# A change to a kernel

A Trainium2 kernel in raw Bass. Each change is traced through the code before it is run; then its result is given, and at the end why.

## The inputs

From the reference program:

~~~python
kernel_name = 'mk_prb_d1_jaxref_r8_5b982f'
~~~

The reference program's inputs, by name, type and shape:

~~~text
L0_attn_x: float32 [2, 512, 512]
L0_attn_wq_w: float32 [512, 512]
L0_attn_wq_b: float32 [512]
L0_attn_wk_w: float32 [16, 512]
L0_attn_wk_b: float32 [16]
L0_attn_wv_w: float32 [16, 512]
L0_attn_wv_b: float32 [16]
L0_attn_wo_w: float32 [512, 512]
L0_attn_wo_b: float32 [512]
L0_ffn_w_gate: float32 [8, 170, 64]
L0_ffn_w_up: float32 [8, 170, 64]
L0_ffn_w_down: float32 [8, 64, 170]
~~~

## The kernel

This version passes the check below. Parts that the changes do not touch are left out, as marked.

~~~python
import numpy as np
import concourse.bass as bass
from concourse import mybir
from contextlib import ExitStack
FP32 = mybir.dt.float32
BF16 = mybir.dt.bfloat16
FP16 = mybir.dt.float16
ALU = mybir.AluOpType
ACT = mybir.ActivationFunctionType
AX = mybir.AxisListType
P = 128
B, T, D = 2, 512, 512
TOK = B * T
NT = TOK // P
TT = T // P
DC = D // P
H, HD = 32, 16
VW = 3 * HD + 1
SW = 64
J, OD, HID = 8, D // 8, 170
F = J * HID
MF = -(-F // P)
FL = F - (MF - 1) * P
GH = 4
NG = B * H // GH
GB = NG // B
GW = GH * T
PAIRS = [(0, 0), (0, 1), (0, 2), (1, 0), (1, 1), (2, 0)]
BANDS = len(PAIRS) * HD
ROWS = BANDS + 2
KV = BANDS + HD
QSLOTS = 4
SLOTS = 4
BLOCKS = [(kc, t) for t in range(TT) for kc in range(t + 1)]
NBLK = len(BLOCKS)
UNITS = [(1, (0, 1, 2, 3), 2), (0, (0, 1, 2, 3), 4), (2, (0, 1), 1), (2, (2, 3), 1), (3, (0, 1), 1), (3, (2, 3), 1)]
NU = len(UNITS)
UNIT_AT = {0: 0, 2: 1, 3: 2, 5: 3, 7: 4, 9: 5}
UNIT_BLOCKS = list(UNIT_AT)
DOWN_AT = (0, 2, 5, 7)
DOWN_TILES = len(DOWN_AT)
OUT_TILES = 2
OUT_AT = {3: [(0, 0)], 4: [(0, 1)], 5: [(0, 2)], 6: [(0, 3)], 7: [(1, 0)], 8: [(1, 1)], 9: [(1, 2), (1, 3)]}
TRANSPOSED_AT, COPIED_AT = (1, 5), (3, 7)
SUMS_AT = [[], [], [(2, 0), (2, 1)], [(2, 2), (2, 3)], [(3, 0)], [(3, 1)], [(3, 2)], [(3, 3), (1, 0)],
           [(1, 1), (1, 2)], [(1, 3), (0, 0), (0, 1), (0, 2), (0, 3)]]
FIRST_SUMS, FIRST_TILE_3, FIRST_LOW_TILES = (min(s for s, sums in enumerate(SUMS_AT) if any(t in tiles for t, _ in sums))
                                             for tiles in ((0, 1, 2, 3), (3,), (0, 1)))
LAST_SUMS = [[(t, h) for sums in SUMS_AT for t, h in sums if t // 2 == u][-1] for u in range(2)]
LAST_BLOCK = [max(s for s, (_, u) in enumerate(BLOCKS) if u == t) for t in range(TT)]
MAXIMA_AT = 2
MAXIMA_BANK = 3
COPIED_AFTER = 1
LOW_DVE = (3, 6)
LOW_AFTER = (2, 4)
LOW_POOL = [s for s in range(NBLK) if s not in LOW_DVE]
EPS = 1e-5
XS = 1024.0
HS = 0.125
PS = 1024.0
MASKED = -1e30
def build(nc, x, wqT, wkvT, woT, bq, bkv, bo, wg, wu, wd, signs, bands, out):
    ctx = ExitStack()
    with ctx:
        def sb(name, shape, dt=FP32):
            return ctx.enter_context(nc.sbuf_tensor(name, shape, dt))
        def sem(name):
            return ctx.enter_context(nc.semaphore(name))
        x_sb = sb("x_sb", [P, NT, D])
        xn = sb("xn", [P, TT, D])
        attnT = xn[:, 0:2, :].rearrange("p s (c q) -> p s c q", c=DC)
        xnT = sb("xnT", [P, DC, TOK])
        mdT = xnT[:].rearrange("p c t -> p (c t)").bitcast(FP16)[:, 0:MF * D].rearrange("p (m n) -> p m n", m=MF)
        attn = xnT[:].rearrange("p c t -> p (c t)").rearrange("p (t n) -> p t n", t=NT)
        xhi = sb("xhi", [P, DC, TOK], FP16)
        xlo = sb("xlo", [P, DC, TOK], FP16)
        wq_sb = sb("wq_sb", [P, DC, D])
        wkv_sb = sb("wkv_sb", [P, DC, KV])
        wo_sb = sb("wo_sb", [P, DC, D])
        bq_sb = sb("bq_sb", [P, DC])
# ... lines 81 to 87 left out
        tern = sb("tern", [P, F], FP16)
        mgu = sb("mgu", [P, 2, DC, F], FP16)
        mg, mu = mgu[:, 0], mgu[:, 1]
        full = mgu[:].rearrange("p w c f -> p (w c f)").bitcast(FP32)[:, 0:NBLK * GH * P].rearrange("p (s n) -> p s n", s=NBLK)
        md = sb("md", [P, DC, F], FP16)
        hbuf = sb("hbuf", [P, 2, MF, TOK], FP16)
        probs = hbuf[:, :, 0:NBLK, :].rearrange("p g n (a c) -> p g n a c", a=2)
        under = hbuf[:, 1].rearrange("p m t -> p (m t)").bitcast(BF16)
        qpart = under[:, 0:12 * T].rearrange("p (r s t) -> p r s t", r=3, s=QSLOTS)
        kpart = under[0:BANDS, 12 * T:15 * T].rearrange("p (r t) -> p r t", r=3)
# ... lines 98 to 120 left out
        fscale = sb("fscale", [P, 1])
# ... lines 122 to 131 left out
        ps = ctx.enter_context(nc.psum_tensor("ps", [P, 8, 512], FP32))
        q_dram = nc.dram_tensor("q_parts", [3, D, TOK], BF16, kind="Internal").ap()
        m_dram = nc.dram_tensor("minus_maxima", [NG, 2 * GH * TT, P], BF16, kind="Internal").ap()
# ... lines 135 to 154 left out
        mdt_ready, down_ready, down_used = sem("mdt_ready"), sem("down_ready"), sem("down_used")
# ... lines 156 to 161 left out
        high_ready, low_ready, plow_ready = sem("high_ready"), sem("low_ready"), sem("plow_ready")
        vchain = sem("vchain")
        rden_ready = sem("rden_ready")
        sums_ready, osum_ready, normed = ([sem(f"{name}{u}") for u in range(2)] for name in ("sums_ready", "osum_ready", "normed"))
        at_ready, attnT_ready, o_ready, y_ready, y_out = (sem("at_ready"), sem("attnT_ready"), sem("o_ready"), sem("y_ready"),
                                                          sem("y_out"))
        block = ctx.enter_context(nc.Block())
        STEPS = [(-1, -1, "md"), (-1, 0, "mrd"), (-1, 1, "mre"), (0, 0, "mres"), (0, 1, "mreswp"), "loop",
                 (6, 0, "mreswp"), (6, 1, "reswpo"), (6, 2, "eswpo"), (6, 3, "swp")]
        LOOPED = (1, 6)
        def group(i, o):
            return 2 * i + o
        @block.sync
        def _(sp):
            x_t = x.rearrange("(n p) d -> p n d", p=P)
            for i in range(2):
                sp.dma_start(x_sb[:, 2 * i:2 * i + 2, :], x_t[:, 2 * i:2 * i + 2, :]).then_inc(x_ld[i], 16)
            sp.dma_start(wq_sb[:], wqT.rearrange("(c p) n -> p c n", p=P)).then_inc(wq_ld, 16)
            for i in range(2, 4):
                sp.dma_start(x_sb[:, 2 * i:2 * i + 2, :], x_t[:, 2 * i:2 * i + 2, :]).then_inc(x_ld[i], 16)
            for i, w in enumerate((wg, wu, wd)):
                sp.dma_start(raw[:, i * F:(i + 1) * F], w).then_inc(raw_ld[i], 16)
# ... lines 184 to 191 left out
            def load_stack(i, o):
                g = group(i, o)
                for r, (part, _) in enumerate(PAIRS):
                    sp.dma_start(
                        qstack[r * HD:(r + 1) * HD, bass.ds((g % SLOTS) * GW, GW)].rearrange("d (h t) -> d h t", h=GH),
                        q_dram[part, bass.ds((g % GB) * GH * HD, GH * HD), bass.ds((g // GB) * T, T)]
                        .rearrange("(h d) t -> d h t", d=HD)).then_inc(stack_ld[o % 2], 16)
            def load_maxima(i, o):
                g = group(i, o)
                sp.wait_ge(mt_read, g + 1)
                sp.dma_start(m_dram[bass.ds(g, 1)].squeeze(0), mrows[:, o % 2, :]).then_inc(mrow_st[o % 2], 16)
                sp.wait_ge(mrow_st[o % 2], 16 * (i + o // 2 + 1))
                sp.dma_start(qstack[BANDS:ROWS, bass.ds((g % SLOTS) * GW, GW)],
                             m_dram[bass.ds(g, 1)].squeeze(0).rearrange("(r s) q -> r (s q)", r=2)).then_inc(mrow_ld[o % 2], 16)
# ... lines 206 to 209 left out
            load_stack(0, 1)
            sp.wait_ge(stack_ld[0], 16 * len(PAIRS))
            load_stack(0, 2)
            sp.wait_ge(stack_ld[1], 16 * len(PAIRS))
            load_stack(0, 3)
            def step(i, o, what, stack):
                if stack:
                    sp.wait_ge(cols_ready, NBLK * (group(i, o) + 1))
                    load_stack(i, o + 4)
                if "r" in what:
                    load_maxima(i, o + 2)
            for st in STEPS:
                if st == "loop":
                    with sp.Fori(*LOOPED) as i:
                        for o in range(2):
                            step(i, o, "mreswp", True)
                else:
                    step(*st, st[0] == 0)
            out_t = out.rearrange("(n p) d -> p n d", p=P)
            for t in range(NT):
                sp.wait_ge(y_ready, t + 1)
                sp.dma_start(out_t[:, t, :], x_sb[:, t, :]).then_inc(y_out, 16)
            sp.wait_ge(y_out, 16 * NT)
        @block.gpsimd
        def _(pool):
            for m in (identf, ident16, identb, maskq, maskk):
                nc.gpsimd.memset(m[:], 0.0).then_inc(filled, 1)
            nc.gpsimd.memset(ones[:], 1.0).then_inc(filled, 1)
            nc.gpsimd.memset(half[:], -0.5).then_inc(filled, 1)
            nc.gpsimd.memset(v_sb[:, :, VW - 1:VW], 1.0).then_inc(filled, 1)
            pool.wait_ge(filled, 8)
            nc.gpsimd.memset(kstack[BANDS:ROWS, :], 1.0).then_inc(filled, 1)
            pool.wait_ge(filled, 9)
            for m in (identf, ident16, identb):
# ... lines 244 to 249 left out
            def rsqrt(b):
                pool.wait_ge(vare_ready, b + 1)
                t = slice(b * TT, (b + 1) * TT)
                nc.gpsimd.tensor_tensor(rstd[:, t], vare[:, t], half[:, t], ALU.pow).then_inc(rstd_ready, 1)
            def q_rest(u):
                s = u % 2
                pool.wait_ge(qf_ready, u + 1)
                pool.wait_ge(q1_ready, u + 1)
                if u >= 2:
                    pool.wait_ge(q2_ready, u - 1)
                    pool.wait_ge(q3_ready, u - 1)
                nc.gpsimd.tensor_tensor(qr[:, s, :], qf[:, s, :], qpart[:, 0, u % QSLOTS, :], ALU.subtract).then_inc(qr_ready, 1)
            def q_third(u):
                pool.wait_ge(qr_ready, u + 1)
                pool.wait_ge(q2_ready, u + 1)
                nc.gpsimd.tensor_tensor(qpart[:, 2, u % QSLOTS, :], qr[:, u % 2, :], qpart[:, 1, u % QSLOTS, :],
                                        ALU.subtract).then_inc(q3_ready, 1)
            def k_rest(b):
                pool.wait_ge(k1_ready, b + 1)
                nc.gpsimd.tensor_tensor(kr, kf, kpart[:, 0, :], ALU.subtract).then_inc(kr_ready, 1)
            def k_third(b):
                pool.wait_ge(kr_ready, b + 1)
                pool.wait_ge(k2_ready, b + 1)
                nc.gpsimd.tensor_tensor(kpart[:, 2, :], kr, kpart[:, 1, :], ALU.subtract).then_inc(k3_ready, 1)
            def k_bands(b):
                pool.wait_ge(kband_ready, 3 * (b + 1))
                nc.gpsimd.tensor_tensor(kband[:, 0, :], kband[:, 0, :], kband[:, 1, :], ALU.add).then_inc(ksum_ready, 1)
                pool.wait_ge(ksum_ready, b + 1)
                nc.gpsimd.tensor_tensor(kstack[0:BANDS, b * T:(b + 1) * T], kband[:, 0, :], kband[:, 2, :],
                                        ALU.add).then_inc(kstack_ready, 1)
# ... lines 280 to 306 left out
            def hidden_low(m, b, rows):
                n = 2 * m + b
                pool.wait_ge(hid_ready, n + 1)
                pool.wait_ge(hhi_ready, n + 1)
                cols = slice(b * T, (b + 1) * T)
                nc.gpsimd.tensor_tensor(hbuf[0:rows, 1, bass.ds(m, 1), cols].squeeze(1), hid[0:rows, b, :],
                                        hbuf[0:rows, 0, bass.ds(m, 1), cols].squeeze(1), ALU.subtract).then_inc(hlo_ready, 1)
            for s in range(QSLOTS):
                pool.wait_ge(q_out[s], 16 * B * DC // QSLOTS)
# ... lines 316 to 320 left out
            def step(i, o, what):
                if "e" not in what:
                    return
                e, par = group(i, o + 1), (o + 1) % 2
                for s in LOW_POOL:
                    pool.wait_ge(high_ready, NBLK * e + s + 1)
                    nc.gpsimd.tensor_tensor(probs[:, par, s, 1, :], full[:, s, :], probs[:, par, s, 0, :],
                                            ALU.subtract).then_inc(plow_ready, 1)
            for st in STEPS:
                if st == "loop":
                    with pool.Fori(*LOOPED) as i:
                        for o in range(2):
                            step(i, o, "mreswp")
                else:
                    step(*st)
        @block.scalar
        def _(act):
# ... lines 338 to 343 left out
            def q_first(u):
                s = u % QSLOTS
                act.wait_ge(q_ready, u + 1)
                if u >= QSLOTS:
                    act.wait_ge(q_out[s], 16 * (u // QSLOTS))
                nc.scalar.activation(qpart[:, 0, s, :], ps[:, 2 + u % DC, :], ACT.Identity,
                                     bias=bq_sb[:, u % DC:u % DC + 1]).then_inc(q1_ready, 1)
            def q_second(u):
                act.wait_ge(qr_ready, u + 1)
                nc.scalar.activation(qpart[:, 1, u % QSLOTS, :], qr[:, u % 2, :], ACT.Copy).then_inc(q2_ready, 1)
            def k_first(b):
                act.wait_ge(k_ready, b + 1)
                if b:
                    act.wait_ge(kstack_ready, b)
                    act.wait_ge(v_ready, b)
                nc.scalar.activation(kvf, ps[0:KV, 6, :], ACT.Identity, bias=bkv_sb[:, 0:1]).then_inc(kf_ready, 1)
                act.wait_ge(kf_ready, b + 1)
                nc.scalar.activation(kpart[:, 0, :], kf, ACT.Copy).then_inc(k1_ready, 1)
            def k_second(b):
                act.wait_ge(kr_ready, b + 1)
                nc.scalar.activation(kpart[:, 1, :], kr, ACT.Copy).then_inc(k2_ready, 1)
            def k_masked(b):
                act.wait_ge(k2_ready, b + 1)
                act.wait_ge(k3_ready, b + 1)
                for r in range(3):
                    nc.scalar.activation(kband[:, r, :], kpart[:, r, :], ACT.Copy,
                                         scale=bands_sb[:, r:r + 1]).then_inc(kband_ready, 1)
# ... lines 371 to 400 left out
            def hidden(m, b, rows):
                n = 2 * m + b
                cols = slice(b * T, (b + 1) * T)
                act.wait_ge(gate_ready, n + 1)
                nc.scalar.activation(sig[0:rows, b, :], ps[0:rows, 2 * b, :], ACT.Sigmoid,
                                     scale=gscale[0:rows, 0:1]).then_inc(sig_ready, 1)
                act.wait_ge(hid_ready, n + 1)
                nc.scalar.activation(hbuf[0:rows, 0, bass.ds(m, 1), cols].squeeze(1), hid[0:rows, b, :],
                                     ACT.Copy).then_inc(hhi_ready, 1)
# ... lines 410 to 419 left out
            def copy_transposed(t):
                act.wait_ge(at_ready, t + 1)
                if t >= 2:
                    act.wait_ge(o_ready, t - 1)
                nc.scalar.activation(attnT[:, t % 2], ps[:, t % 2, :].rearrange("p (c q) -> p c q", c=DC),
                                     ACT.Copy).then_inc(attnT_ready, 1)
            def step(i, o, what):
                if "e" not in what:
                    return
                e, par = group(i, o + 1), (o + 1) % 2
                for s in range(NBLK + 1):
                    if "o" in what and s in COPIED_AT:
                        copy_transposed(OUT_TILES * (o - 1) + COPIED_AT.index(s))
                    if s < NBLK:
                        act.wait_ge(cols_ready, NBLK * e + s + 1)
                        if s == 0 and "w" in what:
                            act.wait_ge(sums_ready[0], e - 1)
                        if "s" in what:
                            if s in LOW_DVE:
                                act.wait_ge(low_ready, len(LOW_DVE) * (e - 1) + LOW_DVE.index(s) + 1)
                            else:
                                act.wait_ge(plow_ready, len(LOW_POOL) * (e - 1) + LOW_POOL.index(s) + 1)
                        nc.scalar.activation(full[:, s, :], ps[:, 4 + s % 2, :], ACT.Exp,
                                             scale=float(HD) ** -0.5).then_inc(exp_ready, 1)
                    if s:
                        h = s - 1
                        act.wait_ge(exp_ready, NBLK * e + h + 1)
                        nc.scalar.activation(probs[:, par, h, 0, :], full[:, h, :], ACT.Copy).then_inc(high_ready, 1)
            for st in STEPS:
                if st == "loop":
                    with act.Fori(*LOOPED) as i:
                        for o in range(2):
                            step(i, o, "mreswp")
                else:
                    step(*st)
            for t in range(OUT_TILES * 2, NT):
                copy_transposed(t)
        @block.vector
        def _(dve):
            def statistics(b):
                for n in range(b * TT, (b + 1) * TT):
                    dve.wait_ge(x_ld[n // 2], 16)
                    nc.vector.bn_stats(stats[:, n, :], x_sb[:, n, :]).then_inc(stats_done, 1)
                for n in range(b * TT, (b + 1) * TT):
                    dve.wait_ge(stats_done, n + 1)
                    nc.vector.bn_aggr(mv[:, n, :], stats[:, n, :]).then_inc(mv_done, 1)
                dve.wait_ge(mv_done, (b + 1) * TT)
                t = slice(b * TT, (b + 1) * TT)
                nc.vector.tensor_scalar(vare[:, t], mv[:, t, 1], EPS, None, ALU.add).then_inc(vare_ready, 1)
            def normalise(b):
                dve.wait_ge(rstd_ready, b + 1)
                for n in range(b * TT, (b + 1) * TT):
                    if b:
                        dve.wait_ge(xt_ready, n - TT + 1)
                    nc.vector.tensor_scalar(xn[:, n % TT, :], x_sb[:, n, :], mv[:, n, 0:1], rstd[:, n:n + 1],
                                            ALU.subtract, ALU.mult).then_inc(xn_ready, 1)
            def x_low(b):
                dve.wait_ge(xnT_ready, (b + 1) * TT)
                dve.wait_ge(xhi_ready, (b + 1) * TT)
                t = slice(b * T, (b + 1) * T)
                for c in range(DC):
                    last = nc.vector.scalar_tensor_tensor(out=xlo[:, c, t], in0=xnT[:, c, t], scalar=XS,
                                                          in1=xhi[:, c, t], op0=ALU.mult, op1=ALU.subtract)
                last.then_inc(xlo_ready, 1)
            def q_full(u):
                s = u % 2
                dve.wait_ge(q1_ready, u + 1)
                if u >= 2:
                    dve.wait_ge(qr_ready, u - 1)
                nc.vector.tensor_scalar(qf[:, s, :], ps[:, 2 + u % DC, :], bq_sb[:, u % DC:u % DC + 1], None,
                                        ALU.add).then_inc(qf_ready, 1)
            vlinks = [0]
            def vlink(ins):
                vlinks[0] += 1
                ins.then_inc(vchain, 1)
                dve.wait_ge(vchain, vlinks[0])
            def v_parts(b):
                dve.wait_ge(v_ready, b + 1)
                vp = v_sb[:, b * TT:(b + 1) * TT, 0:3 * HD].rearrange("p t (r d) -> p r t d", r=3)
                vlink(nc.vector.tensor_copy(vf[:].rearrange("p t d -> p (t d)"), ps[:, 7, 0:TT * HD]))
                vlink(nc.vector.tensor_copy(vp[:, 0], vf[:]))
                vlink(nc.vector.tensor_tensor(vr[:], vf[:], vp[:, 0], ALU.subtract))
                vlink(nc.vector.tensor_copy(vp[:, 1], vr[:]))
                nc.vector.tensor_tensor(vp[:, 2], vr[:], vp[:, 1], ALU.subtract).then_inc(vsb_ready, 1)
            def ternary(w):
                cols = slice(w * F, (w + 1) * F)
                if w:
                    dve.wait_ge(built, DC * w)
                nc.vector.tensor_scalar(neg[:], raw[:, cols], nthr[:, w:w + 1], None, ALU.is_lt).then_inc(neg_done, 1)
                dve.wait_ge(neg_done, w + 1)
                nc.vector.scalar_tensor_tensor(out=tern[:], in0=raw[:, cols], scalar=thr[:, w:w + 1], in1=neg[:],
                                               op0=ALU.is_gt, op1=ALU.subtract).then_inc(tern_done, 1)
                dve.wait_ge(tern_done, w + 1)
            def expand(c, kind, dst):
                for k in range(J):
                    j = (2 * c) ^ k
                    last = nc.vector.tensor_scalar(dst[:, c, k * HID:(k + 1) * HID], tern[:, j * HID:(j + 1) * HID],
                                                   signs_sb[:, kind, c, k:k + 1], None, ALU.mult)
                last.then_inc(built, 1)
# ... lines 519 to 561 left out
            def hidden(m, b, rows, first=False):
                n = 2 * m + b
                dve.wait_ge(sig_ready, n + 1)
                nc.vector.scalar_tensor_tensor(out=gated[0:rows, b, :], in0=ps[0:rows, 2 * b, :], scalar=HS / (XS * XS),
                                               in1=sig[0:rows, b, :], op0=ALU.mult, op1=ALU.mult).then_inc(gated_ready, 1)
                dve.wait_ge(gated_ready, n + 1)
                dve.wait_ge(up_ready, n + 1)
                if not first:
                    dve.wait_ge(hlo_ready, n - 1)
                nc.vector.tensor_tensor(hid[0:rows, b, :], ps[0:rows, 2 * b + 1, :], gated[0:rows, b, :],
                                        ALU.mult).then_inc(hid_ready, 1)
            for b in range(B):
                hidden(0, b, P, first=True)
# ... lines 575 to 582 left out
            for m in range(1, MF, 2):
                dve.wait_ge(mdt_ready, m + 1)
                nc.vector.tensor_copy(mdT[:, m, :], ps[:, 4 + m % 4, 0:D // 2].bitcast(FP16)).then_inc(mdT_ready[1], 1)
            dve.wait_ge(xb_ready, 1)
            def add_down(tile):
                dve.wait_ge(down_ready, tile + 1)
                nc.vector.scalar_tensor_tensor(out=x_sb[:, tile, :], in0=ps[:, 6 + tile % 2, :], scalar=fscale[:, 0:1],
                                               in1=x_sb[:, tile, :], op0=ALU.mult, op1=ALU.add).then_inc(down_used, 1)
            def add_output(t):
                dve.wait_ge(o_ready, t + 1)
                nc.vector.tensor_tensor(x_sb[:, t, :], ps[:, 2 + t % 2, :], x_sb[:, t, :], ALU.add).then_inc(y_ready, 1)
            def combine(i, o, u):
                g, t = group(i, o), slice(2 * u, 2 * u + 2)
                dve.wait_ge(sums_ready[u], g + 1)
                sums = ps[:, 6 + u, :].rearrange("p (s e) -> p s e", e=SW)
                nc.vector.reciprocal(rden[:, t].rearrange("p t h -> p (t h)"), sums[:, :, VW - 1]).then_inc(rden_ready, 1)
                nc.vector.tensor_reduce(osum[:, t].rearrange("p t h d -> p (t h) d"),
                                        sums[:, :, 0:3 * HD].rearrange("p s (r d) -> p s d r", r=3),
                                        axis=AX.X, op=ALU.add).then_inc(osum_ready[u], 1)
            def attention(i, o, u):
                g, t = group(i, o), slice(2 * u, 2 * u + 2)
                dve.wait_ge(osum_ready[u], g + 1)
                dst = attn[:, bass.ds((g // GB) * TT + 2 * u, 2), bass.ds((g % GB) * GH * HD, GH * HD)]
                nc.vector.tensor_tensor(dst.rearrange("p t (h d) -> p t h d", h=GH), osum[:, t],
                                        rden[:, t].unsqueeze(3).to_broadcast([P, 2, GH, HD]), ALU.mult).then_inc(normed[u], 1)
            def step(i, o, what):
                def maxima(n):
                    if "m" not in what:
                        return
                    g, par = group(i, o + 3), (o + 3) % 2
                    t, heads, per = UNITS[n]
                    keys = (t + 1) * P
                    banks = slice(2 * (n % 2), 2 * (n % 2) + len(heads) // per)
                    dve.wait_ge(rows_ready, NU * g + n + 1)
                    if t < 2:
                        src = ps[:, banks, 0:per * keys].rearrange("p b (h k) -> p (b h) k", h=per)
                    else:
                        src = ps[:, banks, 0:keys]
                    nc.vector.tensor_reduce(negm[:, par, heads[0]:heads[-1] + 1, t], src, axis=AX.X, op=ALU.max,
                                            negate=True).then_inc(rows_used, 1)
                def low(n):
                    if "e" not in what:
                        return
                    e, par, s = group(i, o + 1), (o + 1) % 2, LOW_DVE[n]
                    dve.wait_ge(high_ready, NBLK * e + s + 1)
                    nc.vector.tensor_tensor(probs[:, par, s, 1, :], full[:, s, :], probs[:, par, s, 0, :],
                                            ALU.subtract).then_inc(low_ready, 1)
                def columns():
                    if "r" not in what:
                        return
                    g, par = group(i, o + 2), o % 2
                    dve.wait_ge(mt_ready, g + 1)
                    if "s" in what:
                        dve.wait_ge(mrow_st[par], 16 * (i + o // 2 + 1))
                    nc.vector.tensor_copy(mrows[:, par, :], ps[0:2 * GH * TT, MAXIMA_BANK, 0:P // 2].bitcast(BF16)).then_inc(mt_read, 1)
                for n in range(NU):
                    for s in range(UNIT_BLOCKS[n - 1] + 1 if n else 0, UNIT_BLOCKS[n] + 1):
                        if "d" in what and s in DOWN_AT:
                            add_down(DOWN_TILES * (o + 1) + DOWN_AT.index(s))
                    maxima(n)
                    if n == 0 and "p" in what:
                        combine(i, o - 1, 0)
                    if n == 1 and "p" in what:
                        attention(i, o - 1, 0)
                    if n == COPIED_AFTER:
                        columns()
                    if n in LOW_AFTER:
                        low(LOW_AFTER.index(n))
                    if n == 4 and "s" in what:
                        combine(i, o, 1)
                    if n == 5 and "s" in what:
                        attention(i, o, 1)
                if "o" in what:
                    for tile in range(OUT_TILES):
                        add_output(OUT_TILES * (o - 1) + tile)
                if "m" in what:
                    g, par = group(i, o + 3), (o + 3) % 2
                    dve.wait_ge(rows_used, NU * (g + 1))
                    if "e" in what:
                        dve.wait_ge(mt_ready, g - 1)
                    flat, shift = negm[:, par].rearrange("p h t -> p (h t)"), float(np.log(PS)) * HD ** 0.5
                    nc.vector.tensor_scalar(mparts[:, par, 0, :], flat, shift, None, ALU.add).then_inc(m1_ready, 1)
                    dve.wait_ge(m1_ready, g + 1)
                    nc.vector.scalar_tensor_tensor(out=mparts[:, par, 1, :], in0=flat, scalar=shift, in1=mparts[:, par, 0, :],
                                                   op0=ALU.add, op1=ALU.subtract).then_inc(mparts_ready, 1)
            for st in STEPS:
                if st == "loop":
                    with dve.Fori(*LOOPED) as i:
                        for o in range(2):
                            step(i, o, "mreswp")
                else:
                    step(*st)
            combine(*STEPS[-1][0:2], 0)
# ... lines 676 to 679 left out
        def _(pe):
            pe.wait_ge(consts, 5)
            def transposes(n):
                pe.wait_ge(xn_ready, n + 1)
                if n >= 2:
                    pe.wait_ge(xnT_ready, n - 1)
                    pe.wait_ge(xhi_ready, n - 1)
                for c in range(DC):
                    last = nc.tensor.transpose(ps[:, n % 2, c * P:(c + 1) * P], xn[:, n % TT, c * P:(c + 1) * P], identf[:])
                last.then_inc(xt_ready, 1)
            def project_q(u):
                b, m = u // DC, u % DC
                if b:
                    pe.wait_ge(q1_ready, m + 1)
                    pe.wait_ge(qf_ready, m + 1)
                for c in range(DC):
                    last = nc.tensor.matmul(ps[:, 2 + m, :], wq_sb[:, c, m * P:(m + 1) * P], xnT[:, c, b * T:(b + 1) * T],
                                            start=c == 0, stop=c == DC - 1)
                last.then_inc(q_ready, 1)
            def project_kv(b):
                if b:
                    pe.wait_ge(kf_ready, b)
                for c in range(DC):
                    last = nc.tensor.matmul(ps[0:KV, 6, :], wkv_sb[:, c, :], xnT[:, c, b * T:(b + 1) * T],
                                            start=c == 0, stop=c == DC - 1)
                last.then_inc(k_ready, 1)
            def transpose_v(b):
                pe.wait_ge(kf_ready, b + 1)
                if b:
                    pe.wait_ge(vsb_ready, b)
                else:
                    pe.wait_ge(total_read, 1)
                for i in range(TT):
                    last = nc.tensor.transpose(ps[:, 7, i * HD:(i + 1) * HD], kvf[BANDS:KV, i * P:(i + 1) * P],
                                               identf[BANDS:KV, BANDS:KV])
                last.then_inc(v_ready, 1)
# ... lines 716 to 765 left out
            for m in range(MF):
# ... lines 767 to 769 left out
                for c in range(DC):
                    last = nc.tensor.transpose(ps[0:rows, 4 + m % 4, c * P // 2:(c + 1) * P // 2].bitcast(FP16),
                                               md[:, c, m * P:m * P + rows], ident16[:])
                last.then_inc(mdt_ready, 1)
            pe.wait_ge(mdT_ready[0], -(-MF // 2))
            pe.wait_ge(mdT_ready[1], MF // 2)
            pe.wait_ge(hlo_ready, 2 * MF)
            pe.wait_ge(hhi_ready, 2 * MF)
            def down(tile):
                if tile >= 2:
                    pe.wait_ge(down_used, tile - 1)
                for m in range(MF):
                    rows = P if m < MF - 1 else FL
                    for h in range(2):
                        last = nc.tensor.matmul(ps[:, 6 + tile % 2, :], hbuf[0:rows, h, m, tile * P:(tile + 1) * P], mdT[0:rows, m, :],
                                                start=m == 0 and h == 0, stop=m == MF - 1 and h == 1)
                last.then_inc(down_ready, 1)
            pe.wait_ge(kstack_ready, B)
            def attention_transposes(t):
                if t >= 2:
                    pe.wait_ge(attnT_ready, t - 1)
                for c in range(DC):
                    last = nc.tensor.transpose(ps[:, t % 2, c * P:(c + 1) * P], attn[:, t, c * P:(c + 1) * P], identf[:])
                last.then_inc(at_ready, 1)
            def project_out(t, chunks=range(DC)):
                if chunks[0] == 0:
                    pe.wait_ge(attnT_ready, t + 1)
                    if t >= 2:
                        pe.wait_ge(y_ready, t - 1)
                for c in chunks:
                    last = nc.tensor.matmul(ps[:, 2 + t % 2, :], attnT[:, t % 2, c, :], wo_sb[:, c, :],
                                            start=c == 0, stop=c == DC - 1, skip_group_check=True)
                if chunks[-1] == DC - 1:
                    last.then_inc(o_ready, 1)
            def step(i, o, what):
                for s, (kc, t) in enumerate(BLOCKS):
                    if "d" in what and s in DOWN_AT:
                        down(DOWN_TILES * (o + 1) + DOWN_AT.index(s))
                    if "o" in what and s in TRANSPOSED_AT:
                        tile = OUT_TILES * (o - 1) + TRANSPOSED_AT.index(s)
                        if tile == 0:
                            pe.wait_ge(rows_used, NU * NG)
                            pe.wait_ge(normed[0], GB)
                            pe.wait_ge(normed[1], GB)
                        attention_transposes(tile)
                    for k, c in OUT_AT.get(s, []) if "o" in what else []:
# ... lines 816 to 844 left out
                    if "r" in what and s == MAXIMA_AT:
# ... lines 846 to 849 left out
                        nc.tensor.transpose(ps[0:2 * GH * TT, MAXIMA_BANK, 0:P // 2].bitcast(BF16),
                                            mparts[:, par].rearrange("p a s -> p (a s)"), identb[:]).then_inc(mt_ready, 1)
                    if "e" in what:
                        g = group(i, o + 1)
                        if s == 0:
                            pe.wait_ge(mrow_ld[(o + 1) % 2], 16 * (i + (o + 1) // 2 + 1))
                        if "s" in what or s >= 2:
                            pe.wait_ge(exp_ready, NBLK * g + s - 1)
                        qs = qstack[:, bass.ds((g % SLOTS) * GW, GW)].rearrange("r (h q) -> r h q", h=GH)
                        cols = ps[:, 4 + s % 2, :].rearrange("p (h q) -> p h q", h=GH)
# ... lines 860 to 862 left out
                        nc.tensor.matmul(cols, kstack[:, bass.ds((g // GB) * T + kc * P, P)], qs[:, :, t * P:(t + 1) * P],
                                         start=kc != t, stop=True).then_inc(cols_ready, 1)
                    if "s" in what:
                        g, par = group(i, o), o % 2
                        if s == FIRST_SUMS and "w" not in what:
                            pe.wait_ge(down_used, NT)
                        if s == FIRST_SUMS and "w" in what:
                            pe.wait_ge(normed[1], g)
                        for bound, upto in ((FIRST_SUMS, LAST_BLOCK[2]), (FIRST_TILE_3, NBLK - 1)):
                            if s == bound:
                                pe.wait_ge(low_ready, len(LOW_DVE) * g + sum(b <= upto for b in LOW_DVE))
                                pe.wait_ge(plow_ready, len(LOW_POOL) * g + sum(b <= upto for b in LOW_POOL))
                                pe.wait_ge(high_ready, NBLK * g + upto + 1)
                        if s == FIRST_LOW_TILES and "w" in what:
                            pe.wait_ge(normed[0], g)
                        for qt, h in SUMS_AT[s]:
                            for kt in range(qt + 1):
                                for a in range(2):
                                    last = nc.tensor.matmul(
                                        ps[:, 6 + qt // 2, ((qt % 2) * GH + h) * SW:((qt % 2) * GH + h) * SW + VW],
                                        probs[:, par, BLOCKS.index((kt, qt)), a, h * P:(h + 1) * P],
                                        v_sb[:, bass.ds((g // GB) * TT + kt, 1), :].squeeze(1),
                                        start=kt == 0 and a == 0, stop=kt == qt and a == 1)
                            if (qt, h) in LAST_SUMS:
                                last.then_inc(sums_ready[qt // 2], 1)
            for st in STEPS:
                if st == "loop":
                    with pe.Fori(*LOOPED) as i:
                        for o in range(2):
                            step(i, o, "mreswp")
                else:
                    step(*st)
            pe.wait_ge(normed[0], NG)
            pe.wait_ge(normed[1], NG)
            attention_transposes(TT)
            for t in range(TT, NT):
# ... lines 899 to 901 left out
def octonion_signs():
    s = np.zeros((J, J, J), np.float32)
    s[0, 0, 0] = 1.0
    for i in range(1, J):
        s[0, i, i] = s[i, 0, i] = 1.0
        s[i, i, 0] = -1.0
    for a, b, c in [(1, 2, 3), (1, 4, 5), (1, 7, 6), (2, 4, 6), (2, 5, 7), (3, 4, 7), (3, 6, 5)]:
        for p, q, r in ((a, b, c), (b, c, a), (c, a, b)):
            s[p, q, r], s[q, p, r] = 1.0, -1.0
    return s
def slots(w, component_last):
    w = w.transpose(0, 2, 1) if component_last else w
    halves = [w[[j ^ h for j in range(J)]].transpose(1, 0, 2).reshape(OD, F) for h in range(2)]
    return np.ascontiguousarray(np.concatenate(halves, 0))
def kernel(**inputs):
# ... lines 917 to 947 left out
    args = [nc.dram_tensor(k, v.shape, mybir.dt.from_np(v.dtype), kind="ExternalInput").ap() for k, v in arrays.items()]
    out = nc.dram_tensor("out", (TOK, D), FP32, kind="ExternalOutput").ap()
# ... lines 950 to 953 left out
~~~

## The check

Each version is built for the chip and then run in the instruction-level simulator with its race detector on. The run must end, and the outputs must be finite and agree with the reference within bounds. A version can fail by a data race, a semaphore race, a deadlock, NaN or inf, wrong values, a read of memory that it has not written, or a refusal by the build. The simulator fills memory that was never written with NaN and refuses most reads of bytes that still belong to an earlier tile.

## Change 1, to the kernel above

~~~diff
--- before.py
+++ after.py
@@ -36,14 +36,15 @@
 UNITS = [(1, (0, 1, 2, 3), 2), (0, (0, 1, 2, 3), 4), (2, (0, 1), 1), (2, (2, 3), 1), (3, (0, 1), 1), (3, (2, 3), 1)]
 NU = len(UNITS)
 UNIT_AT = {0: 0, 2: 1, 3: 2, 5: 3, 7: 4, 9: 5}
-UNIT_BLOCKS = list(UNIT_AT)
-DOWN_AT = (0, 2, 5, 7)
-DOWN_TILES = len(DOWN_AT)
+DOWN_BANK = 7
+DOWN_WHOLE = {1: (0, 2), 2: (2, 3), 3: (3, 5), 4: (5, 6), 5: (6, 7), 6: (7, 8), 7: (8, 9), 8: (9, 10), 9: (10, MF)}
+DOWN_HALF = [{2: (0, 1), 5: (1, 2), 6: (2, 4), 8: (4, 5), 9: (5, 6)}, {1: (6, 7), 3: (7, 8), 5: (8, 9), 6: (9, 10), 8: (10, MF)}]
 OUT_TILES = 2
 OUT_AT = {3: [(0, 0)], 4: [(0, 1)], 5: [(0, 2)], 6: [(0, 3)], 7: [(1, 0)], 8: [(1, 1)], 9: [(1, 2), (1, 3)]}
 TRANSPOSED_AT, COPIED_AT = (1, 5), (3, 7)
-SUMS_AT = [[], [], [(2, 0), (2, 1)], [(2, 2), (2, 3)], [(3, 0)], [(3, 1)], [(3, 2)], [(3, 3), (1, 0)],
-           [(1, 1), (1, 2)], [(1, 3), (0, 0), (0, 1), (0, 2), (0, 3)]]
+HELD = 5
+SUMS_AT = [[], [], [(2, 0), (2, 1), (2, 2)], [(2, 3), (3, 0)], [(3, 1), (3, 2)], [(3, 3)], [], [(1, 0), (1, 1)],
+           [(1, 2), (1, 3)], [(0, 0), (0, 1), (0, 2), (0, 3)]]
 FIRST_SUMS, FIRST_TILE_3, FIRST_LOW_TILES = (min(s for s, sums in enumerate(SUMS_AT) if any(t in tiles for t, _ in sums))
                                              for tiles in ((0, 1, 2, 3), (3,), (0, 1)))
 LAST_SUMS = [[(t, h) for sums in SUMS_AT for t, h in sums if t // 2 == u][-1] for u in range(2)]
@@ -67,14 +68,16 @@
         def sem(name):
             return ctx.enter_context(nc.semaphore(name))
         x_sb = sb("x_sb", [P, NT, D])
-        xn = sb("xn", [P, TT, D])
-        attnT = xn[:, 0:2, :].rearrange("p s (c q) -> p s c q", c=DC)
+        work = sb("work", [P, 2, TT, D])
+        xn, wq_sb = work[:, 0], work[:, 1]
+        flat_work = work[:].rearrange("p a t n -> p (a t n)")
+        attnT = flat_work[:, 0:2 * D].rearrange("p (s c q) -> p s c q", s=2, c=DC)
+        full = flat_work[:, 2 * D:(2 + HELD) * D].rearrange("p (s n) -> p s n", s=HELD)
         xnT = sb("xnT", [P, DC, TOK])
-        mdT = xnT[:].rearrange("p c t -> p (c t)").bitcast(FP16)[:, 0:MF * D].rearrange("p (m n) -> p m n", m=MF)
         attn = xnT[:].rearrange("p c t -> p (c t)").rearrange("p (t n) -> p t n", t=NT)
-        xhi = sb("xhi", [P, DC, TOK], FP16)
-        xlo = sb("xlo", [P, DC, TOK], FP16)
-        wq_sb = sb("wq_sb", [P, DC, D])
+        mdT = sb("mdT", [P, MF, D], FP16)
+        xhl = sb("xhl", [P, 2, DC, TOK], FP16)
+        xhi, xlo = xhl[:, 0], xhl[:, 1]
         wkv_sb = sb("wkv_sb", [P, DC, KV])
         wo_sb = sb("wo_sb", [P, DC, D])
         bq_sb = sb("bq_sb", [P, DC])
@@ -88,10 +91,12 @@
         tern = sb("tern", [P, F], FP16)
         mgu = sb("mgu", [P, 2, DC, F], FP16)
         mg, mu = mgu[:, 0], mgu[:, 1]
-        full = mgu[:].rearrange("p w c f -> p (w c f)").bitcast(FP32)[:, 0:NBLK * GH * P].rearrange("p (s n) -> p s n", s=NBLK)
         md = sb("md", [P, DC, F], FP16)
+        pairs = mgu[:].rearrange("p w c f -> p (w c f)")[:, 0:2 * NBLK * GH * P].rearrange("p (a s n) -> p a s n", a=2, s=NBLK)
+        highs = md[:].rearrange("p c f -> p (c f)")[:, 0:NBLK * GH * P].rearrange("p (s n) -> p s n", s=NBLK)
+        lows = xhl[:].rearrange("p a c t -> p (a c t)")[:, 0:NBLK * GH * P].rearrange("p (s n) -> p s n", s=NBLK)
+        probs = [[pairs[:, 0], pairs[:, 1]], [highs, lows]]
         hbuf = sb("hbuf", [P, 2, MF, TOK], FP16)
-        probs = hbuf[:, :, 0:NBLK, :].rearrange("p g n (a c) -> p g n a c", a=2)
         under = hbuf[:, 1].rearrange("p m t -> p (m t)").bitcast(BF16)
         qpart = under[:, 0:12 * T].rearrange("p (r s t) -> p r s t", r=3, s=QSLOTS)
         kpart = under[0:BANDS, 12 * T:15 * T].rearrange("p (r t) -> p r t", r=3)
@@ -166,7 +171,7 @@
         at_ready, attnT_ready, o_ready, y_ready, y_out = (sem("at_ready"), sem("attnT_ready"), sem("o_ready"), sem("y_ready"),
                                                           sem("y_out"))
         block = ctx.enter_context(nc.Block())
-        STEPS = [(-1, -1, "md"), (-1, 0, "mrd"), (-1, 1, "mre"), (0, 0, "mres"), (0, 1, "mreswp"), "loop",
+        STEPS = [(-1, -1, "mD"), (-1, 0, "mrD"), (-1, 1, "mreD"), (0, 0, "mres"), (0, 1, "mreswp"), "loop",
                  (6, 0, "mreswp"), (6, 1, "reswpo"), (6, 2, "eswpo"), (6, 3, "swp")]
         LOOPED = (1, 6)
         def group(i, o):
@@ -222,7 +227,7 @@
                 if st == "loop":
                     with sp.Fori(*LOOPED) as i:
                         for o in range(2):
-                            step(i, o, "mreswp", True)
+                            step(i, o, "mreswpd", True)
                 else:
                     step(*st, st[0] == 0)
             out_t = out.rearrange("(n p) d -> p n d", p=P)
@@ -324,13 +329,13 @@
                 e, par = group(i, o + 1), (o + 1) % 2
                 for s in LOW_POOL:
                     pool.wait_ge(high_ready, NBLK * e + s + 1)
-                    nc.gpsimd.tensor_tensor(probs[:, par, s, 1, :], full[:, s, :], probs[:, par, s, 0, :],
+                    nc.gpsimd.tensor_tensor(probs[par][1][:, s, :], full[:, s % HELD, :], probs[par][0][:, s, :],
                                             ALU.subtract).then_inc(plow_ready, 1)
             for st in STEPS:
                 if st == "loop":
                     with pool.Fori(*LOOPED) as i:
                         for o in range(2):
-                            step(i, o, "mreswp")
+                            step(i, o, "mreswpd")
                 else:
                     step(*st)
         @block.scalar
@@ -434,22 +439,23 @@
                         act.wait_ge(cols_ready, NBLK * e + s + 1)
                         if s == 0 and "w" in what:
                             act.wait_ge(sums_ready[0], e - 1)
-                        if "s" in what:
-                            if s in LOW_DVE:
-                                act.wait_ge(low_ready, len(LOW_DVE) * (e - 1) + LOW_DVE.index(s) + 1)
+                        if s >= HELD or "s" in what:
+                            back, ge = (s - HELD, e) if s >= HELD else (s - HELD + NBLK, e - 1)
+                            if back in LOW_DVE:
+                                act.wait_ge(low_ready, len(LOW_DVE) * ge + LOW_DVE.index(back) + 1)
                             else:
-                                act.wait_ge(plow_ready, len(LOW_POOL) * (e - 1) + LOW_POOL.index(s) + 1)
-                        nc.scalar.activation(full[:, s, :], ps[:, 4 + s % 2, :], ACT.Exp,
+                                act.wait_ge(plow_ready, len(LOW_POOL) * ge + LOW_POOL.index(back) + 1)
+                        nc.scalar.activation(full[:, s % HELD, :], ps[:, 4 + s % 2, :], ACT.Exp,
                                              scale=float(HD) ** -0.5).then_inc(exp_ready, 1)
                     if s:
                         h = s - 1
                         act.wait_ge(exp_ready, NBLK * e + h + 1)
-                        nc.scalar.activation(probs[:, par, h, 0, :], full[:, h, :], ACT.Copy).then_inc(high_ready, 1)
+                        nc.scalar.activation(probs[par][0][:, h, :], full[:, h % HELD, :], ACT.Copy).then_inc(high_ready, 1)
             for st in STEPS:
                 if st == "loop":
                     with act.Fori(*LOOPED) as i:
                         for o in range(2):
-                            step(i, o, "mreswp")
+                            step(i, o, "mreswpd")
                 else:
                     step(*st)
             for t in range(OUT_TILES * 2, NT):
@@ -584,17 +590,23 @@
                 dve.wait_ge(mdt_ready, m + 1)
                 nc.vector.tensor_copy(mdT[:, m, :], ps[:, 4 + m % 4, 0:D // 2].bitcast(FP16)).then_inc(mdT_ready[1], 1)
             dve.wait_ge(xb_ready, 1)
-            def add_down(tile):
+            def add_down(i, o, what):
+                if "D" in what:
+                    tile, row = o + 1, x_sb[:, o + 1, :]
+                elif "d" in what and o == 1:
+                    tile, row = i + 2, x_sb[:, bass.ds(i + 2, 1), :].squeeze(1)
+                else:
+                    return
                 dve.wait_ge(down_ready, tile + 1)
-                nc.vector.scalar_tensor_tensor(out=x_sb[:, tile, :], in0=ps[:, 6 + tile % 2, :], scalar=fscale[:, 0:1],
-                                               in1=x_sb[:, tile, :], op0=ALU.mult, op1=ALU.add).then_inc(down_used, 1)
+                nc.vector.scalar_tensor_tensor(out=row, in0=ps[:, DOWN_BANK, :], scalar=fscale[:, 0:1], in1=row,
+                                               op0=ALU.mult, op1=ALU.add).then_inc(down_used, 1)
             def add_output(t):
                 dve.wait_ge(o_ready, t + 1)
                 nc.vector.tensor_tensor(x_sb[:, t, :], ps[:, 2 + t % 2, :], x_sb[:, t, :], ALU.add).then_inc(y_ready, 1)
             def combine(i, o, u):
                 g, t = group(i, o), slice(2 * u, 2 * u + 2)
                 dve.wait_ge(sums_ready[u], g + 1)
-                sums = ps[:, 6 + u, :].rearrange("p (s e) -> p s e", e=SW)
+                sums = ps[:, 6, :].rearrange("p (s e) -> p s e", e=SW)
                 nc.vector.reciprocal(rden[:, t].rearrange("p t h -> p (t h)"), sums[:, :, VW - 1]).then_inc(rden_ready, 1)
                 nc.vector.tensor_reduce(osum[:, t].rearrange("p t h d -> p (t h) d"),
                                         sums[:, :, 0:3 * HD].rearrange("p s (r d) -> p s d r", r=3),
@@ -625,7 +637,7 @@
                         return
                     e, par, s = group(i, o + 1), (o + 1) % 2, LOW_DVE[n]
                     dve.wait_ge(high_ready, NBLK * e + s + 1)
-                    nc.vector.tensor_tensor(probs[:, par, s, 1, :], full[:, s, :], probs[:, par, s, 0, :],
+                    nc.vector.tensor_tensor(probs[par][1][:, s, :], full[:, s % HELD, :], probs[par][0][:, s, :],
                                             ALU.subtract).then_inc(low_ready, 1)
                 def columns():
                     if "r" not in what:
@@ -636,9 +648,6 @@
                         dve.wait_ge(mrow_st[par], 16 * (i + o // 2 + 1))
                     nc.vector.tensor_copy(mrows[:, par, :], ps[0:2 * GH * TT, MAXIMA_BANK, 0:P // 2].bitcast(BF16)).then_inc(mt_read, 1)
                 for n in range(NU):
-                    for s in range(UNIT_BLOCKS[n - 1] + 1 if n else 0, UNIT_BLOCKS[n] + 1):
-                        if "d" in what and s in DOWN_AT:
-                            add_down(DOWN_TILES * (o + 1) + DOWN_AT.index(s))
                     maxima(n)
                     if n == 0 and "p" in what:
                         combine(i, o - 1, 0)
@@ -652,6 +661,7 @@
                         combine(i, o, 1)
                     if n == 5 and "s" in what:
                         attention(i, o, 1)
+                add_down(i, o, what)
                 if "o" in what:
                     for tile in range(OUT_TILES):
                         add_output(OUT_TILES * (o - 1) + tile)
@@ -669,7 +679,7 @@
                 if st == "loop":
                     with dve.Fori(*LOOPED) as i:
                         for o in range(2):
-                            step(i, o, "mreswp")
+                            step(i, o, "mreswpd")
                 else:
                     step(*st)
             combine(*STEPS[-1][0:2], 0)
@@ -775,15 +785,26 @@
             pe.wait_ge(mdT_ready[1], MF // 2)
             pe.wait_ge(hlo_ready, 2 * MF)
             pe.wait_ge(hhi_ready, 2 * MF)
-            def down(tile):
-                if tile >= 2:
-                    pe.wait_ge(down_used, tile - 1)
-                for m in range(MF):
+            def down(i, o, what, s):
+                if "D" in what:
+                    tile, pieces = o + 1, DOWN_WHOLE
+                elif "d" in what:
+                    tile, pieces = i + 2, DOWN_HALF[o]
+                else:
+                    return
+                if s not in pieces:
+                    return
+                first, end = pieces[s]
+                if first == 0 and ("d" in what or tile):
+                    pe.wait_ge(down_used, tile)
+                cols = slice(tile * P, (tile + 1) * P) if "D" in what else bass.ds(tile * P, P)
+                for m in range(first, end):
                     rows = P if m < MF - 1 else FL
                     for h in range(2):
-                        last = nc.tensor.matmul(ps[:, 6 + tile % 2, :], hbuf[0:rows, h, m, tile * P:(tile + 1) * P], mdT[0:rows, m, :],
-                                                start=m == 0 and h == 0, stop=m == MF - 1 and h == 1)
-                last.then_inc(down_ready, 1)
+                        last = nc.tensor.matmul(ps[:, DOWN_BANK, :], hbuf[0:rows, h, m, cols], mdT[0:rows, m, :],
+                                                start=m == 0 and h == 0, stop=m == MF - 1 and h == 1, skip_group_check=True)
+                if end == MF:
+                    last.then_inc(down_ready, 1)
             pe.wait_ge(kstack_ready, B)
             def attention_transposes(t):
                 if t >= 2:
@@ -803,8 +824,7 @@
                     last.then_inc(o_ready, 1)
             def step(i, o, what):
                 for s, (kc, t) in enumerate(BLOCKS):
-                    if "d" in what and s in DOWN_AT:
-                        down(DOWN_TILES * (o + 1) + DOWN_AT.index(s))
+                    down(i, o, what, s)
                     if "o" in what and s in TRANSPOSED_AT:
                         tile = OUT_TILES * (o - 1) + TRANSPOSED_AT.index(s)
                         if tile == 0:
@@ -864,23 +884,21 @@
                                          start=kc != t, stop=True).then_inc(cols_ready, 1)
                     if "s" in what:
                         g, par = group(i, o), o % 2
-                        if s == FIRST_SUMS and "w" not in what:
-                            pe.wait_ge(down_used, NT)
                         if s == FIRST_SUMS and "w" in what:
-                            pe.wait_ge(normed[1], g)
+                            pe.wait_ge(normed[0], g)
                         for bound, upto in ((FIRST_SUMS, LAST_BLOCK[2]), (FIRST_TILE_3, NBLK - 1)):
                             if s == bound:
                                 pe.wait_ge(low_ready, len(LOW_DVE) * g + sum(b <= upto for b in LOW_DVE))
                                 pe.wait_ge(plow_ready, len(LOW_POOL) * g + sum(b <= upto for b in LOW_POOL))
                                 pe.wait_ge(high_ready, NBLK * g + upto + 1)
-                        if s == FIRST_LOW_TILES and "w" in what:
-                            pe.wait_ge(normed[0], g)
+                        if s == FIRST_LOW_TILES:
+                            pe.wait_ge(normed[1], g + 1)
                         for qt, h in SUMS_AT[s]:
                             for kt in range(qt + 1):
                                 for a in range(2):
                                     last = nc.tensor.matmul(
-                                        ps[:, 6 + qt // 2, ((qt % 2) * GH + h) * SW:((qt % 2) * GH + h) * SW + VW],
-                                        probs[:, par, BLOCKS.index((kt, qt)), a, h * P:(h + 1) * P],
+                                        ps[:, 6, ((qt % 2) * GH + h) * SW:((qt % 2) * GH + h) * SW + VW],
+                                        probs[par][a][:, BLOCKS.index((kt, qt)), h * P:(h + 1) * P],
                                         v_sb[:, bass.ds((g // GB) * TT + kt, 1), :].squeeze(1),
                                         start=kt == 0 and a == 0, stop=kt == qt and a == 1)
                             if (qt, h) in LAST_SUMS:
@@ -889,7 +907,7 @@
                 if st == "loop":
                     with pe.Fori(*LOOPED) as i:
                         for o in range(2):
-                            step(i, o, "mreswp")
+                            step(i, o, "mreswpd")
                 else:
                     step(*st)
             pe.wait_ge(normed[0], NG)
~~~

### Trace

1. The diff, in order.
- Constants: `UNIT_BLOCKS`, `DOWN_AT`, `DOWN_TILES` go. `DOWN_BANK = 7`, `DOWN_WHOLE`, `DOWN_HALF`, `HELD = 5` come. `SUMS_AT` is redistributed. `UNIT_AT` stays.
- SBUF: `xn` and `wq_sb` become halves of `work`. `attnT` and a five-slot `full` lie in `flat_work`. `mdT` gets its own tensor. `xhi` and `xlo` merge into `xhl`.
- `probs` moves from `hbuf` to `mgu` (parity 0) and to `md` and `xhl` (parity 1).
- `STEPS` uses "D" for three steps; the loop string gains "d" on all engines.
- Pool, ACT and DVE low and high parts: new `probs` indexing and `s % HELD`. ACT gets a slot-reuse wait.
- DVE: `add_down` once per step, reading bank 7; `combine` reads bank 6 for both halves.
- PE: `down` in pieces into bank 7; sums all into bank 6. `down_used >= NT` is removed, the `normed` waits are exchanged and one becomes `g + 1`.

2. Sizes of views. `flat_work` has 2*4*512 = 4096 fp32 and `full` ends at 7*512 = 3584. `pairs` takes 10240 of 10880 fp16 in `mgu`. `highs` takes 5120 of 5440 in `md`; `lows` takes 5120 of 8192 in `xhl`. All fit. Growth is `mdT`, 11*512*2 = 11264 bytes per partition; the allocations in lines 81 to 87 and 98 to 131 are partly left out, so the total cannot be formed.

3. Are old contents dead when the new views are first written? The first "e" step is (-1, 1), with e = 0 and parity 0. ACT waits `cols_ready` before writing `full`, and the PE increments it after the projections, the gate and up matmuls and the md transposes. The Trainium skill's TensorE page says matmuls start and complete in program order, so reads of `xn`, `wq_sb`, `mgu`, `md` and `xhl` have ended. `hbuf` is no longer overwritten, so late `down` tiles still find it. `attn` in `xnT` no longer covers `mdT`. Closed.

4. `full` with five slots. For e = 0, s = 5, `back` = 0 and ACT waits `plow_ready >= 1`. At s = 8, `back` = 3, and ACT waits `low_ready >= 1`, which DVE gives after unit 2. For e = 1, s = 1, `back` = 6 of group 0, `low_ready >= 2`, given after unit 4 of the earlier step. The high copy of the old block precedes on ACT, and each low part waits on that copy's `high_ready`. Slot reuse is covered.

5. `probs` reuse. Group e overwrites parity of group e-2. ACT at s = 0 waits `sums_ready[0] >= e - 1`. The last sums of group e-2 are the low tiles at s = 9, counted as e-1. Closed.

6. Down tiles. Steps (-1, -1), (-1, 0), (-1, 1) give tiles 0, 1, 2; loop i = 1..5 gives 3..7. `DOWN_WHOLE` covers m 0 to 11 in order. `DOWN_HALF[0]` covers 0 to 6 and `DOWN_HALF[1]` covers 6 to 11. Only m = 0, h = 0 has `start`, and nothing else printed writes bank 7 in the steps. Tile 1 waits `down_used >= 1`, tile 3 waits 3, tile 7 waits 7. DVE adds at o + 1 and at i + 2 when o is 1, after `down_ready >= tile + 1`. Before tile 0, the waits on both `mdT_ready` semaphores cover the transposes in bank 7. Counts agree.

7. Bank 6 shared by both halves. A slot is `((qt % 2) * GH + h) * SW`, so tiles 2 and 0 use the same columns, 3 and 1 likewise. New `SUMS_AT` puts tiles 2 and 3 at s = 2 to 5, tiles 0 and 1 at s = 7 to 9. So `FIRST_SUMS` = 2, `FIRST_TILE_3` = 3, `FIRST_LOW_TILES` = 7. `LAST_SUMS[1]` = (3, 3), raised at s = 5.

8. First guard: at s = 2 with "w", `pe.wait_ge(normed[0], g)`. DVE meets it with `combine(i, o - 1, 0)` at n = 0 and `attention(i, o - 1, 0)` at n = 1, after `maxima(1)`. Unit 1 belongs to block 2 by `UNIT_AT = {0: 0, 2: 1, ...}`. The score lines 816 to 844 are left out, but stand before the `"s" in what` part of the same block, so unit 1 is issued before this wait. No cycle here.

9. Second guard: `if s == FIRST_LOW_TILES: pe.wait_ge(normed[1], g + 1)`, at s = 7 of the same group. Which instruction raises `normed[1]` to g + 1? Only `attention(i, o, 1)`, at `if n == 5 and "s" in what`. In that trip of the DVE loop `maxima(n)` stands first.

10. Step (0, 0), "mres", by hand. g = 0 for sums; maxima handle group(0, 3) = 3.
- PE, s = 5: tile 3 is finished, `sums_ready[1]` = 1. At s = 7 unit 4 is issued, then the block 7 columns, then PE stops at `normed[1] >= 1`, now 0.
- DVE, n = 4: `maxima(4)` passes with unit 4. `low(1)` waits for block 6 of group 1, which ACT can deliver. `combine(0, 0, 1)` finds `sums_ready[1] >= 1`.
- DVE, n = 5: `maxima(5)` executes `dve.wait_ge(rows_ready, NU * g + n + 1)` = 6*3 + 6 = 24. Unit 5 belongs to block 9 (`9: 5`). The PE queue is held at block 7.
- `attention(0, 0, 1)` lies behind that wait on DVE, so `normed[1]` stays 0.
PE waits for DVE and DVE for PE.

11. Could unit 5 be issued earlier in the left-out lines? The removed DVE loop ran block indices up to `UNIT_BLOCKS[n]`, that is 9 for n = 5, before `maxima(5)`, which agrees with `UNIT_AT` as block to unit. `UNIT_AT` itself has not moved. Could another path raise `normed[1]`? `attention` is its only printed incrementer, and the earlier steps have neither "s" nor "p". Before the change the same-group wait did not exist: `normed[1] >= g` at s = 2 asked for the previous group only.

12. Does anything fail sooner? Steps (-1, -1) to (-1, 1) contain no sums, and steps 4 and 6 found their waits satisfied. The space sum stays open.

13. The forecast is a deadlock in step (0, 0): PE at block 7 on `normed[1] >= 1`, DVE in `maxima(5)` on `rows_ready >= 24`. It holds on every schedule, since both queues run in program order. What remains uncertain is the hidden placement of unit 5 and the unseen space total.

Verdict before the run: it deadlocks (chance of passing: 6 in 100).

### Result

The version deadlocked.

~~~text
DeadlockException: Deadlock detected!
simulate(): machine quiescent with 53 timeline(s) still parked — deadlock:
  core 0 I-144: parked on SemWait { wait: SyncWait { sync_type: semaphore, id: 176, ant_name: Some("cols_ready"), wait_mode: sem_ge_imm, wait_value: Some(20), wait_reg: None }, receive_overhead_ns: 0 }
  core 0 I-1783: parked on SemWait { wait: SyncWait { sync_type: semaphore, id: 170, ant_name: Some("rows_ready"), wait_mode: sem_ge_imm, wait_value: Some(24), wait_reg: None }, receive_overhead_ns: 7 }
  core 0 I-2798: parked on SemWait { wait: SyncWait { sync_type: semaphore, id: 188, ant_name: Some("normed1"), wait_mode: sem_ge_imm, wait_value: Some(1), wait_reg: None }, receive_overhead_ns: 29 }
[cut]
~~~

## Why change 1 failed

Another version passed the same check. Against the failing version:

~~~diff
--- before.py
+++ after.py
@@ -651,15 +651,13 @@
                     maxima(n)
                     if n == 0 and "p" in what:
                         combine(i, o - 1, 0)
-                    if n == 1 and "p" in what:
                         attention(i, o - 1, 0)
                     if n == COPIED_AFTER:
                         columns()
                     if n in LOW_AFTER:
                         low(LOW_AFTER.index(n))
-                    if n == 4 and "s" in what:
+                    if n == 3 and "s" in what:
                         combine(i, o, 1)
-                    if n == 5 and "s" in what:
                         attention(i, o, 1)
                 add_down(i, o, what)
                 if "o" in what:
~~~

The two banks for the sums become one, bank 6, so tiles 0 and 1 must wait until tiles 2 and 3 of the same group have been read. PE now does this with `pe.wait_ge(normed[1], g + 1)` at block 7 (`FIRST_LOW_TILES`). The only increment of `normed[1]` is `attention(i, o, 1)`, placed at `n == 5`, behind `maxima(5)` on DVE. In step (0, 0) that maxima needs `rows_ready` 6 * 3 + 5 + 1 = 24, and unit 5 belongs to block 9 (`UNIT_AT`), which PE has not reached. So PE waits for `normed1` 1 and DVE for `rows_ready` 24, both in the message. The wait for `cols_ready` 20 fits SP's wait in step (0, 1), NBLK * (1 + 1), before `load_stack(0, 5)`; with PE held at block 7 the count stays at 18, so it cannot be met (ACT itself would be held earlier, at 19 for block 8 of group 1).

The rule comes from the code: a wait must not depend on an increment that its own queue feeds later. In the kernel before the change, `normed[1]` was asked only for `g`, the previous group, and tiles 2 and 3 had bank 7.

Moving `combine(i, o, 1)` and `attention(i, o, 1)` to `n == 3` cures it: unit 3 belongs to block 5, where `sums_ready[1]` is raised, before block 7. Moving `attention(i, o - 1, 0)` to `n == 0` is not shown to be needed (not run apart). A chip would hang too: each queue's waits are in program order and the cycle is in the code.

The trace in hindsight. Steps 9 and 10 decided it: the same-group wait at block 7 against `maxima(5)` needing 24. The message names both waits, `normed1` 1 and `rows_ready` 24. Steps 3, 8, 10 and 11 rested on left-out PE lines for the order of earlier work or the placing of the units; the result settles unit 5, since `rows_ready` 24 is never met while PE is parked, while unit 1 in step 8 stays likely, as step (0, 0) has no "w". The space total left open in steps 2 and 12 is settled: the version was built and simulated.

To carry over. When two accumulations that had separate PSUM banks are made to share one, a wait on the previous group becomes a wait on the same group: find the increment that meets it and check that no instruction ahead of it on its engine waits for work that the waiting engine issues later.
